# A change to a kernel

A Trainium2 kernel in raw Bass. Each change is traced through the code before it is run; then its result is given, and at the end why.

## The inputs

From the reference program:

~~~python
kernel_name = 'mk_flamingo_gated_d1_seqx_r4_68bb3c'
~~~

The reference program's inputs, by name, type and shape:

~~~text
x: float32 [16, 112, 512]
ctx_512: float32 [16, 375, 128]
g_xattn: float32 [1]
g_ffn: float32 [1]
L0_xattn_Wq: float32 [2048, 512]
L0_xattn_w_kc_q: float32 [16, 128, 384]
L0_xattn_w_kc_kv: float32 [16, 128, 128]
L0_xattn_W_qr: float32 [16, 384, 64]
L0_xattn_W_kr: float32 [16, 128, 64]
L0_xattn_Wo: float32 [512, 2048]
L0_ffn_gate_w: float32 [64, 512]
L0_ffn_gu_w: float32 [64, 256, 512]
L0_ffn_dp_w: float32 [64, 512, 128]
L0_ffn_sh_gate_w: float32 [128, 512]
L0_ffn_sh_up_w: float32 [128, 512]
L0_ffn_sh_down_w: float32 [512, 128]
L0_ffn_sh_gate1_w: float32 [1, 512]
~~~

## The kernel

This version passes the check below. Parts that the changes do not touch are left out, as marked.

~~~python
from contextlib import ExitStack
import numpy as np
import concourse.bass as bass
from concourse import mybir
F32 = mybir.dt.float32
F32R = mybir.dt.float32r
I32 = mybir.dt.int32
U32 = mybir.dt.uint32
ALU = mybir.AluOpType
ACT = mybir.ActivationFunctionType
AX_X = mybir.AxisListType.X
B, S, C = 16, 112, 512
L, D = 375, 128
H, K, Q, R = 16, 128, 384, 64
E, I, TOP = 64, 128, 8
EPS = 1e-5
P = 128
CJ = C // P
# ... lines 19 to 23 left out
GB = 4
# ... lines 25 to 31 left out
TILES = [(rows, n) for places, rows, n in KINDS for _ in range(places)]
CAPS = [rows * n for rows, n in TILES]
# ... lines 34 to 38 left out
ID_AT, W_AT, TO_AT, RW = C, C + 2 * TOP, C + 3 * TOP, C + 4 * TOP
# ... lines 40 to 46 left out
def shape_constants():
# ... lines 48 to 56 left out
    return {
        "c_cos_q": qt(cq), "c_sin_q": qt(sr), "c_cos_k": lt(ck), "c_sin_k": lt(skn),
        "c_ident": np.eye(P, dtype=np.float32),
# ... lines 60 to 62 left out
        "c_minus_half": np.full((P, 1), -0.5, np.float32),
# ... lines 64 to 93 left out
NROWS = 3
# ... lines 95 to 98 left out
NF, NO, NX, NW, NV, NP = 3, 4, 8, 2, 4, 4
# ... lines 100 to 177 left out
def x_bank(b):
    return 4 + b if b < GB else 7
# ... lines 180 to 196 left out
def build(nc, a, out):
    with ExitStack() as ctx:
# ... lines 199 to 202 left out
        bank = [ctx.enter_context(nc.psum_tensor(f"bank{i}", [P, 512], F32)) for i in range(8)]
# ... lines 204 to 206 left out
        v_dram = nc.dram_tensor("v_dram", [H, 2, D, C], F32).ap()
        xn2_dram = nc.dram_tensor("xn2_dram", [B * S, C], F32).ap()
        slot_rows = nc.dram_tensor("slot_rows", [E * SPAN, RW], F32).ap()
        parts = nc.dram_tensor("parts", [SPARE + YR, C], F32).ap()
        base = nc.dram_tensor("base", [B * S, C], F32).ap()
# ... lines 212 to 215 left out
        ident = kept("ident", [P, P])
        before = kept("before", [S, S])
# ... lines 218 to 234 left out
        minus_half = kept("minus_half", [P, 1])
# ... lines 236 to 239 left out
        shared_out = kept("shared_out", [I, C])
# ... lines 241 to 247 left out
        with ExitStack() as late_ctx:
            v_late = [[late_ctx.enter_context(nc.sbuf_tensor(f"v_late{h}{p}", [D, C], F32R)) for p in "hl"]
                      for h in V_LATE_WEIGHTS]
        with ExitStack() as fill_ctx:
            blank = fill_ctx.enter_context(nc.sbuf_tensor("blank", [TR, RW], F32))
            early_rows = [fill_ctx.enter_context(nc.sbuf_tensor(f"early_rows{i}", [S, RW], F32)) for i in range(2)]
# ... lines 254 to 259 left out
        v_w = [[sb(f"v_w{i}{p}", [D, C], F32R) for p in "hl"] for i in range(2)]
        with ExitStack() as wo_ctx:
            wo = [wo_ctx.enter_context(nc.sbuf_tensor(f"wo{i}", [K, C], F32)) for i in range(NO)]
        v_w += [[sb(f"v_w{i}{p}", [D, C], F32R) for p in "hl"] for i in range(2, NV)]
        with ExitStack() as late_ctx:
            v_late += [[late_ctx.enter_context(nc.sbuf_tensor(f"v_late{h}{p}", [D, C], F32R)) for p in "hl"]
                       for h in V_LATE_TOKENS]
        xn_t = [sb(f"xn_t{p}", [P, CJ, GB, S], F32R) for p in "hl"]
        x_sb = [sb(f"x_sb{i}", [S, C]) for i in range(NX)]
# ... lines 269 to 275 left out
        row_inv = sb("row_inv", [P, NP])
        xn1 = [sb(f"xn1{i}", [S, C]) for i in range(2)]
        rows = [sb(f"rows{i}", [S, RW]) for i in range(NROWS)] + early_rows
        xn2_t = sb("xn2_t", [P, CJ, S])
        ln_stats = [sb(f"ln_stats{i}", [S, 16]) for i in range(GB + 1)]
        left = sb("left", [S, E])
        mask = sb("mask", [S, E])
        rank_sb = sb("rank_sb", [S, E])
        scratch_e = sb("scratch_e", [S, TOP, E])
        top = sb("top", [S, TOP])
        top_i = sb("top_i", [S, TOP], U32)
        raised = sb("raised", [S, TOP])
        place = sb("place", [S, TOP])
        pos_i = [sb(f"pos_i{i}", [S, TOP], I32) for i in range(NROWS + 2)]
        small = sb("small", [S, 8])
        with ExitStack() as turn_ctx:
            def turn_sb(name, shape, dt=F32):
                return turn_ctx.enter_context(nc.sbuf_tensor(name, shape, dt))
            q_hk = [[turn_sb(f"q_hk{i}{p}", [K, GT], F32R) for p in "hl"] for i in range(2)]
            q_rope = [turn_sb(f"q_rope{i}", [QW, QC, GT]) for i in range(2)]
            q_sin = turn_sb("q_sin", [QW, QC, GT])
            w_m = [turn_sb(f"w_m{i}", [R, Q + D]) for i in range(NF)]
# ... lines 298 to 303 stand in the diff
        with ExitStack() as expert_ctx:
            def expert_sb(name, shape, dt=F32):
                return expert_ctx.enter_context(nc.sbuf_tensor(name, shape, dt))
            w_ex = [expert_sb(f"w_ex{i}", [P, CJ * 2 * I + C]) for i in range(NE)]
            w_gu = [w[:, 0:CJ * 2 * I].rearrange("p (j i) -> p j i", j=CJ) for w in w_ex]
            w_dp = [w[:, CJ * 2 * I:] for w in w_ex]
            w_gu_s = [[expert_sb(f"w_gu_s{i}{p}", [P, CJ, 2 * I], F32R) for p in "hl"] for i in range(2)]
            w_dp_s = [[expert_sb(f"w_dp_s{i}{p}", [I, C], F32R) for p in "hl"] for i in range(3)]
            xg_t = [[expert_sb(f"xg_t{i}{p}", [P, CJ * CAP], F32R) for p in "hl"] for i in range(2)]
            e_tanh = [expert_sb(f"e_tanh{i}", [I, CAP]) for i in range(2)]
            e_half = [expert_sb(f"e_half{i}", [I, CAP]) for i in range(2)]
            e_inner = [expert_sb(f"e_inner{i}", [I, CAP]) for i in range(2)]
            e_inner_s = [[expert_sb(f"e_inner_s{i}{p}", [I, CAP], F32R) for p in "hl"] for i in range(2)]
        p_in = [kept(f"p_in{i}", [P, KY, C]) for i in range(NC)]
        p_sum = [kept(f"p_sum{i}", [P, C]) for i in range(NC)]
        l_xt = kept("l_xt", [P, CJ, TR])
        sh_t = [kept(f"sh_t{i}", [P, I]) for i in range(2)]
        sh_v = [kept(f"sh_v{i}", [P, I]) for i in range(2)]
        x_g = [kept(f"x_g{i}", [P, 3, RW]) for i in range(3)]
        xs_t = [kept(f"xs_t{i}", [P, CJ, P]) for i in range(2)]
        y_sb = [[kept(f"y_sb{i}{t}", [P, C]) for t in range(3)] for i in range(NY)]
        late_tiles = [[kept(f"{n}{i}", [P, C]) for n in ("xs_late", "base_late")] for i in range(EARLY_TILES, CT)]
# ... lines 326 to 331 left out
        early_base = [kept(f"base_early{i}", [P, C]) for i in range(EARLY_TILES)]
# ... lines 333 to 337 left out
        early_xs = [kept(f"xs_early{i}", [P, C]) for i in range(EARLY_TILES)]
# ... lines 339 to 342 left out
        s_first, s_const, s_late, s_zero = sem("s_first"), sem("s_const"), sem("s_late"), sem("s_zero")
        s_const_k = sem("s_const_k")
        s_tanh, s_pad = sem("s_tanh"), sem("s_pad")
        s_wm_ld = [sem(f"s_wm_ld{i}") for i in range(NF)]
        s_m, s_m_copy, s_m_st = sem("s_m"), sem("s_m_copy"), [sem(f"s_m_st{i}") for i in range(NW)]
# ... lines 348 to 350 left out
        s_x = [sem(f"s_x{i}") for i in range(NX)]
# ... lines 352 to 357 left out
        s_bn1, s_rs1, s_nm1 = sem("s_bn1"), sem("s_rs1"), sem("s_nm1")
# ... lines 359 to 388 left out
        lp = {n: sem(f"s_loop_{n}") for n in ("load", "found", "own", "next", "to", "rows", "turn", "turned",
# ... lines 390 to 393 left out
        s_p_out, p_out_from = s_x[:NC], 16 * B // NX
# ... lines 395 to 400 left out
                eng.wait_ge(s_base_st[i], 16 * GB * (NG // 2))
        def wait_rows_put(eng):
            for x in range(E - NY, E):
                eng.wait_ge(s_put[x % NY], 16 * rows_put(x))
        def take(eng, name, value=1):
            eng.wait_ge(lp[name], value)
            eng.sem_clear(lp[name])
        def behind_loop(eng, body):
            eng.wait_ge(s_rounds, 10)
            n = eng.value_load(rounds[0:1, 0:1], min_val=0, max_val=-(-(B * S - min(CAPS)) // TR))
            with eng.If(n > 0):
                wait_rows_put(eng)
                with eng.Fori(0, n) as r:
                    with eng.Fori(0, E) as x:
                        body(eng, r, x)
        def load_slots(eng, x):
            e = eng.value_load(order[0:1, x:x + 1], min_val=0, max_val=E - 1)
            size, n = TILES[x]
            if x >= NXE:
                eng.wait_ge(s_et, FIRST[x - NXE + 1])
                eng.wait_ge(s_own, 3 * (x - NXE) + 1)
            eng.dma_start(x_g[x % NXE][0:size, 0:n, :], slot_rows.rearrange("(e m) w -> e m w", m=SPAN)
# ... lines 423 to 430 stand in the diff
                sp.dma_start(x_sb[b % NX][:], a["x"][b * S:(b + 1) * S, :]).then_inc(s_x[b % NX], 16)
            def load_wq(n):
                if n < H:
                    if n >= NW:
                        sp.wait_ge(s_wq_lo, n - NW + 1)
                    sp.dma_start(wq[n % NW][:], a["w_q"][n]).then_inc(s_wq_ld[n % NW], 16)
            def load_wcq(n):
                if n < H:
                    if n >= NW:
                        sp.wait_ge(s_wcq_lo, n - NW + 1)
                    sp.dma_start(wcq[n % NW][:], a["w_cq"][n]).then_inc(s_wcq_ld[n % NW], 16)
            def store_wq(n):
                if n < H:
                    sp.wait_ge(s_wq_hi, n + 1)
                    sp.wait_ge(s_wq_lo, n + 1)
                    for p in range(2):
                        sp.dma_start(wq_dram[n, p], wq_s[n % 2][p][:].bitcast(F32)).then_inc(s_wq_st[n % 2], 16)
            def store_wcq(n):
                if n < H:
                    sp.wait_ge(s_wcq_hi, n + 1)
                    sp.wait_ge(s_wcq_lo, n + 1)
                    for p in range(2):
# ... lines 453 to 469 left out
            def load_wm(h):
                if h < H:
                    if h >= NF:
                        sp.wait_ge(s_m, h - NF + 1)
                    sp.dma_start(w_m[h % NF][:], a["w_m"][h]).then_inc(s_wm_ld[h % NF], 16)
            def store_m(h):
                sp.wait_ge(s_m_copy, h + 1)
# ... lines 477 to 511 left out
                    sp.wait_ge(s_xn2_st[row_buffer(b)], 16)
                for h in V_LATE:
                    for p in range(2):
                        sp.dma_start(v_late[h - V_LATE[0]][p][:].bitcast(F32), v_dram[h, p]).then_inc(s_v_late, 16)
            def load_context(b):
                if b:
                    sp.wait_ge(s_krope, 6 * (b - 1) + 3)
                sp.dma_start(kv_raw[:], a["ctx"][b].rearrange("(j p) d -> p j d", p=LP)).then_inc(s_kv, 16)
            def load_base(i):
                for dst, src in ((xs, xn2_dram), (base_in, base)):
                    sp.dma_start(dst[i][:], src[i * P:(i + 1) * P, :]).then_inc(s_base_in, 16)
            def load_early():
                sp.wait_ge(s_o, NG * H)
                for i in range(NROWS + 2):
                    sp.wait_ge(s_xn2_st[i], 16 * max(row_uses(b) for b in range(EARLY_BATCHES) if row_buffer(b) == i))
                sp.wait_ge(s_base_st[0], 16 * 2 * GB)
                sp.wait_ge(s_base_st[1], 16 * GB)
                sp.dma_start(spare[:], a["c_spare"]).then_inc(s_spare, 16)
                for i in range(EARLY_TILES):
                    load_base(i)
            def finish(step, b):
                if step == "norm":
                    sp.wait_ge(s_nm2, b + 1)
# ... lines 535 to 545 stand in the diff
            load_wcq(1)
            for h in range(1, NF):
                load_wm(h)
            load_wq(NW)
            load_context(0)
            sp.dma_start(cos_k[:], a["c_cos_k"]).then_inc(s_const_k, 16)
            sp.dma_start(sin_k[:], a["c_sin_k"]).then_inc(s_const_k, 16)
            def load_late():
                sp.dma_start(gates[:, 0:1], a["g_xattn"].partition_broadcast(P)).then_inc(s_late, 16)
                sp.dma_start(gates[:, 1:2], a["g_ffn"].partition_broadcast(P)).then_inc(s_late, 16)
                for dst, src in ((before, "c_before"), (ones, "c_ones"), (expert, "c_expert"),
                                 (expert_entries, "c_expert_entries"), (own_row, "c_own_row"), (lower_first, "c_lower_first"),
                                 (lower_own, "c_lower_own"), (number, "c_number"), (caps, "c_caps"),
                                 (token_w, "token_w"), (shared_out, "shared_out")):
                    sp.dma_start(dst[:], a[src]).then_inc(s_late, 16)
            def fill_slots(n, tile):
                if n == 0:
                    sp.wait_ge(s_blank, 1)
                sp.wait_ge(s_score, tile)
                sp.dma_start(slot_rows[n * SPAN:n * SPAN + CAP, :].rearrange("(p t) w -> p t w", t=CAP // TR),
                             blank[:].unsqueeze(1).to_broadcast([TR, CAP // TR, RW])).then_inc(s_zero, 16)
            def passes(p):
                for h in range(H if p >= NG - 1 else H - NV):
                    load_v(p * H + h + NV)
            for g in range(NG):
                for h in range(H + 2):
                    if h < H:
# ... lines 573 to 583 left out
                        if g == 0:
                            if h:
                                store_m(h - 1)
                            load_wm(h + NF)
# ... lines 588 to 591 left out
                    if h == (H if g else X_AT):
                        for b in range((g + 1) * GB, min((g + 2) * GB, B)):
                            load_x(b)
# ... lines 595 to 659 left out
                take(eng, "stored")
            behind_loop(sp, body)
            wait_rows_put(sp)
            def load_parts(i):
                if i >= NC:
                    sp.wait_ge(s_p_pair, QC * NQ + i - NC + 1)
                sp.dma_start(p_in[i % NC][:], parts[SPARE + i * P * KY:SPARE + (i + 1) * P * KY, :].rearrange("(p k) c -> p k c", k=KY))\
                    .then_inc(s_p_in[i % NC], 16)
            for i in range(NC):
                load_parts(i)
            for i in range(CT):
                if i + NC < CT:
                    load_parts(i + NC)
                sp.wait_ge(s_p_sum, B + i + 1)
                sp.dma_start(out[i * P:(i + 1) * P, :], p_sum[i % NC][:]).then_inc(s_p_out[i % NC], 16)
            for i in range(NC):
                sp.wait_ge(s_p_out[i], p_out_from + 16 * len(range(i, CT, NC)))
        def tensor(pe):
            def products(out_ap, weights, moving, first, last):
                (wh, wl), (mh, ml) = weights, moving
                pe.matmul(out_ap, wh, mh, start=first, stop=False)
                pe.matmul(out_ap, wh, ml, start=False, stop=False)
                return pe.matmul(out_ap, wl, mh, start=False, stop=last)
            def turn_x(b):
                pe.wait_ge(s_nm1, b + 1)
                if b >= GB:
                    pe.wait_ge(s_kt_lo, b - GB + 1)
                    if b == GB:
                        pe.wait_ge(s_v_lo, H)
# ... lines 689 to 695 stand in the diff
                pe.wait_ge(s_krope, 6 * b + 4)
                if b == 0:
                    pe.wait_ge(s_v_lo, CONTEXT_AT - FOLD_AT)
                if b == 1:
                    pe.wait_ge(s_v_lo, H)
                if b + GB - 1 < B:
                    pe.wait_ge(s_xlow, b + GB)
                elif b == B - GB + 1:
                    pe.wait_ge(s_route, NR * (B - GB - LEFT[NG - 2]))
                else:
                    pe.wait_ge(s_kt_lo, b)
                for j in range(LJ):
                    m = pe.transpose(bank[7][:, j * LP:(j + 1) * LP], kv_full[:, j, :], ident[0:LP, 0:LP])
                m.then_inc(s_kt, 1)
            def project(g, h):
                n = g * H + h
                if g:
                    pe.wait_ge(s_wq_ld[n % 2], 16 * H // 2 + 32 * ((n - H) // 2 + 1))
                else:
                    pe.wait_ge(s_wq_hi, n + 1)
                    pe.wait_ge(s_wq_lo, n + 1)
                if h:
# ... lines 718 to 745 left out
            def fold_m(h):
                pe.wait_ge(s_wm_ld[h % NF], 16 * (h // NF + 1))
                if h:
                    pe.wait_ge(s_m_copy, h)
                for c in range(QC):
                    m = pe.matmul(bank[6][0:QW, c * D:(c + 1) * D], w_m[h % NF][:, c * QW:(c + 1) * QW],
                                  w_m[h % NF][:, Q:Q + D], start=True, stop=True)
                m.then_inc(s_m, 1)
# ... lines 754 to 760 left out
            def to_context(g, h):
# ... lines 762 to 764 left out
                else:
                    pe.wait_ge(s_m_copy, h + 1)
# ... lines 767 to 786 left out
            def turn_tile(b, t):
# ... lines 788 to 796 left out
                for j in range(LJ):
                    m = pe.transpose(bank[bk][0:LP, j * P:(j + 1) * P], prob[n % NP][:, j * LP:(j + 1) * LP], ident[:])
# ... lines 799 to 851 left out
            def finish(step, b):
                turned, logits, ranks = route_banks(b)
                if step == "turn":
# ... lines 855 to 866 left out
                    for j in range(CJ):
                        m = pe.transpose(bank[turned][:, j * S:(j + 1) * S], rows[row_buffer(b)][:, j * P:(j + 1) * P],
                                         ident[0:S, 0:S])
                    m.then_inc(s_x2tr, 1)
                if step == "router":
                    pe.wait_ge(s_x2t, b + 1)
                    if b in left_over(b // GB) and b < B - GB - LEFT[NG - 2]:
                        pe.wait_ge(s_ctx_lo, NBK * (b // GB + 2) * GB)
                    if 0 < b < B - GB and b not in left_over(b // GB):
                        pe.wait_ge(s_route, NR * (b - 1) + R_MASK)
                    if b in left_over(NG - 2):
                        pe.wait_ge(s_kt_lo, B)
                    for j in range(CJ):
                        m = pe.matmul(bank[logits][0:S, 0:E], xn2_t[:, j, :], token_w[:, j, 0:E],
                                      start=(j == 0), stop=(j == CJ - 1))
                    m.then_inc(s_token, 1)
                if step == "rank":
                    if b == held(NG)[0]:
                        pe.wait_ge(s_pt_lo, RT * B)
                    pe.wait_ge(s_route, NR * b + R_MASK)
                    pe.matmul(bank[ranks][0:S, 0:E], before[:], mask[:], start=True, stop=False)
                    pe.matmul(bank[ranks][0:S, 0:E], ones[:, 0:S], count[:], start=False, stop=True).then_inc(s_rank, 1)
                if step == "order":
                    pe.wait_ge(s_route, NR * b + R_COUNT)
                    pe.matmul(bank[6][0:E, 0:P], count[:], ones[:], start=True, stop=True)
                    pe.matmul(bank[6][0:E, P:P + E], ones[:, 0:E], count[:], start=True, stop=True).then_inc(s_total, 1)
# ... lines 893 to 898 stand in the diff
            for g in range(NG):
# ... lines 900 to 906 stand in the diff
                    if g == 0 and h == CONTEXT_AT:
                        turn_context(0)
                    for step, b in between(g, 2 * h):
                        finish(step, b)
                    for t in {H: (0,), H + 1: (1, 2)}.get(h, ()):
                        score_tile(g, g * GB, t)
                    if h >= 2:
                        to_context(g, h - 2)
                    if g == 0 and h >= FOLD_AT:
                        fold_v(h - FOLD_AT)
                    for step, b in between(g, 2 * h + 1):
                        finish(step, b)
                if g == 0:
                    pe.wait_ge(s_late, LATE_LOADED)
                for t in range(GB * RT + ALL_LAGS):
                    if EARLY_SCORES <= t < GB * RT:
                        score_tile(g, g * GB + t // RT, t % RT)
                    if g == NG - 1 and t == HALF:
                        for h in range(H):
                            out_head(NG - 1, h, "all")
                    if g == NG - 1 and LATE.get(t):
                        finish(*LATE.get(t))
# ... lines 929 to 938 left out
                    if t < GB * RT:
                        b, i = g * GB + t // RT, t % RT
                        if i == 7 and b + GB < B:
                            turn_x(b + GB)
# ... lines 943 to 952 left out
            def turn(x):
                size, tiles = TILES[x]
                pe.wait_ge(s_xg[x % NXE], 16 * (x // NXE + 1))
                for t in range(tiles):
# ... lines 957 to 959 left out
                    for j in range(CJ):
                        m = pe.transpose(bank[n % 3][:, j * size:(j + 1) * size], x_g[x % NXE][0:size, t, j * P:(j + 1) * P],
                                         ident[0:size, 0:size])
# ... lines 963 to 990 left out
            def body(eng, r, x):
                take(eng, "rows")
                for j in range(CJ):
                    m = eng.transpose(bank[0][:, j * TR:(j + 1) * TR], x_g[0][0:TR, 0, j * P:(j + 1) * P], ident[0:TR, 0:TR])
# ... lines 995 to 1005 left out
            def turn_base(i):
# ... lines 1007 to 1010 left out
                for j in range(CJ):
                    m = pe.transpose(bank[i % 2][:, j * P:(j + 1) * P], xs[i][:, j * P:(j + 1) * P], ident[:])
# ... lines 1013 to 1021 left out
            def shared_turn(i):
# ... lines 1023 to 1025 left out
                pe.transpose(bank[4][:, 0:P], sh_w[i % 2][:], ident[:]).then_inc(s_sh_tr, 1)
            def shared_down(i):
                pe.wait_ge(s_sh_wt, NQ + i + 1)
                if i >= 3:
                    pe.wait_ge(s_p_sum, B + i - 2)
                pe.matmul(bank[5 + i % 3][:], sh_wt[i % 2][:], shared_out[:], start=True, stop=False)
                pe.matmul(bank[5 + i % 3][:], ident[:], base_in[i][:], start=False, stop=True).then_inc(s_sh_out, 1)
            for i in range(CT + 2):
                if i < CT:
                    turn_base(i)
                if 1 <= i <= CT:
                    shared_in(i - 1)
                if i >= 2:
                    shared_turn(i - 2)
                    shared_down(i - 2)
        def vector(dve):
            def stats_x(b):
                dve.wait_ge(s_x[b % NX], 16 * (b // NX + 1))
                if b > GB:
                    dve.wait_ge(s_nm1, b)
                st = ln_stats[min(b, GB)]
                dve.bn_stats(st[:, 0:6], x_sb[b % NX][:]).then_inc(s_bn1, 1)
                dve.wait_ge(s_bn1, 2 * b + 1)
# ... lines 1049 to 1058 stand in the diff
                dve.tensor_tensor(xn_t[1][:, :, b % GB, :],
                                  bank[x_bank(b)][:, 0:CJ * S].rearrange("p (j s) -> p j s", j=CJ), xn_t[0][:, :, b % GB, :], ALU.subtract).then_inc(s_xlow, 1)
            def turn_context(b):
                high, low = kv_t[b % 2]
                dve.wait_ge(s_kt_hi, b + 1)
                dve.tensor_tensor(low[:, 0:L], bank[7][:, 0:L], high[:, 0:L], ALU.subtract).then_inc(s_kt_lo, 1)
            def project(n):
                high, low = q_hk[n % 2]
                dve.wait_ge(s_hk_hi, n + 1)
                dve.tensor_tensor(low[:], bank[0][:, 0:GT], high[:], ALU.subtract).then_inc(s_hk_lo, 1)
            def split_wcq(n):
                high, low = wcq_s[n % 2]
                dve.wait_ge(s_wcq_hi, n + 1)
                dve.tensor_tensor(low[:], wcq[n % NW][:], high[:], ALU.subtract).then_inc(s_wcq_lo, 1)
            def fold_v(h):
                high, low = v_w[h % 2]
                dve.wait_ge(s_v_hi, h + 1)
                dve.tensor_tensor(low[:], bank[7][:], high[:], ALU.subtract).then_inc(s_v_lo, 1)
            def latent(n):
                rope, half = q_rope[n % 2], QW // 2
                for c in range(QC):
                    m = QC * n + c
                    other = (1, 0, 2)[c]
# ... lines 1082 to 1089 left out
                    dve.tensor_tensor(rope[:, c, :].rearrange("p (b s) -> p b s", b=GB), src,
                                      cos_q[:, c, :].unsqueeze(1).to_broadcast([QW, GB, S]), ALU.mult).then_inc(s_rope, 1)
                    for at, to, size in ((0, 0, QW),) if c < 2 else ((0, half, half), (half, 0, half)):
                        table = sin_q[at:at + size, other, :].unsqueeze(1).to_broadcast([size, GB, S])
                        dve.tensor_tensor(q_sin[to:to + size, other, :].rearrange("p (b s) -> p b s", b=GB),
                                          src[at:at + size], table, ALU.mult).then_inc(s_rope, 1)
            def to_context(n):
                h = n % H
                dve.wait_ge(s_qd_hi, n + 1)
                dve.tensor_tensor(q_t[1][:, :, h, :], bank[5][:, 0:GT].rearrange("p (b s) -> p b s", b=GB),
                                  q_t[0][:, :, h, :], ALU.subtract).then_inc(s_qd_lo, 1)
# ... lines 1101 to 1113 left out
            def normalise(n):
                i = n % NP
                if SCALED[n][0] == "dve":
                    dve.wait_ge(s_inv, n + 1)
                    dve.tensor_scalar(prob[i][:], prob[i][:], row_inv[:, i:i + 1], None, ALU.mult)\
                       .then_inc(s_scaled["dve"], 1)
            def split_low(b, t):
# ... lines 1121 to 1123 left out
                dve.tensor_tensor(low, bank[3 + n % 2][0:LP, 0:LJ * P].rearrange("p (j r) -> p j r", j=LJ), high,
                                  ALU.subtract).then_inc(s_pt_lo, 1)
            def keep_context(b, blk):
                n, width = b * NBK + blk, min(TB, RT - TB * blk) * P
                dve.wait_ge(s_ctx_hi, n + 1)
                dve.tensor_tensor(q_rows(1, b, blk * TB * P, width), bank[5 + n % 2][:, 0:width],
                                  q_rows(0, b, blk * TB * P, width), ALU.subtract).then_inc(s_ctx_lo, 1)
            def stats_x2(b):
                st = ln_stats[b % GB]
# ... lines 1133 to 1135 left out
                dve.bn_stats(st[:, 0:6], x_sb[b % NX][:]).then_inc(s_bn2, 1)
                dve.wait_ge(s_bn2, 2 * b + 1)
                dve.bn_aggr(st[:, 6:8], st[:, 0:6]).then_inc(s_bn2, 1)
# ... lines 1139 to 1144 left out
            def keep_x2(b):
                x = x_sb[b % NX]
# ... lines 1147 to 1152 left out
                dve.scalar_tensor_tensor(x[:], bank[out_bank(b)][0:S, :], tanh_g[0:S, 0:1], x[:], ALU.mult, ALU.add)\
                   .then_inc(s_x2, 1)
            def choose(b):
                at, lg = NR * b, bank[route_banks(b)[1]][0:S, 0:E]
                row = rows[row_buffer(b)]
# ... lines 1158 to 1169 left out
                dve.tensor_scalar(small[:, 0:1], top[:, 0:1], -1.0, None, ALU.mult).then_inc(s_route, 1)
# ... lines 1171 to 1177 left out
                dve.tensor_tensor(small[:, 3:4], small[:, 2:3], tanh_g[0:S, 1:2], ALU.mult).then_inc(s_route, 1)
                dve.wait_ge(s_route, at + R_EACH + 2)
                dve.tensor_scalar(row[:, W_AT:TO_AT], raised[:], small[:, 3:4], None, ALU.mult).then_inc(s_route, 1)
                dve.tensor_scalar(row[:, TO_AT:RW], own_row[:], float(b * S * KY), None, ALU.add).then_inc(s_route, 1)
            def put_in_place(b):
# ... lines 1183 to 1186 left out
                dve.tensor_tensor(scratch_e[:], scratch_e[:], rank_sb[:].unsqueeze(1).to_broadcast([S, TOP, E]), ALU.mult)\
# ... lines 1188 to 1193 left out
            def finish(step, b):
# ... lines 1195 to 1198 left out
                if step == "norm":
                    st = ln_stats[b % GB]
                    i, earlier = row_buffer(b), row_before(b)
                    if earlier is not None:
                        dve.wait_ge(s_x2tr, earlier + 1)
                        dve.wait_ge(s_xn2_st[i], 16 * row_uses(earlier))
                        dve.wait_ge(s_slots[i], 16 * TOP * row_uses(earlier))
                    dve.wait_ge(s_rs2, 2 * (b + 1))
                    dve.tensor_scalar(rows[i][:, 0:C], x_sb[b % NX][:], st[:, 6:7], st[:, 0:1], ALU.subtract, ALU.mult)\
                       .then_inc(s_nm2, 1)
                if step == "choose":
                    choose(b)
                if step == "place":
                    put_in_place(b)
                if step == "order":
                    dve.wait_ge(s_total, 1)
                    dve.tensor_copy(total[:], bank[6][0:E, 0:P]).then_inc(s_ranked, 1)
                    dve.tensor_tensor(key_own[:], bank[6][0:E, 0:1], lower_own[:], ALU.add).then_inc(s_ranked, 1)
                    dve.tensor_tensor(key[:], bank[6][0:E, P:P + E], lower_first[:], ALU.add).then_inc(s_ranked, 1)
                    dve.wait_ge(s_ranked, 3)
                    dve.tensor_scalar(left[0:E, :], key[:], key_own[:], 0.0, ALU.is_gt, ALU.add, accum_out=place_of[:])\
                       .then_inc(s_ranked, 1)
                    dve.wait_ge(s_ranked, 4)
                    dve.tensor_scalar(at_place[:], expert[0:E, :], place_of[:], None, ALU.is_equal).then_inc(s_ranked, 1)
# ... lines 1223 to 1240 stand in the diff
                        project(g * H + h)
                    if g == 0 and h < H:
                        split_wcq(h)
                    if g == 0 and h > FOLD_AT:
                        fold_v(h - FOLD_AT - 1)
                    if 1 <= h <= H:
                        latent(g * H + h - 1)
                    if g == 0 and h == CONTEXT_AT:
                        turn_context(0)
                    if h == H + 1:
                        for t in range(EARLY_SCORES):
                            score_tile(g * GB * RT + t)
                        for t in range(EARLY_SCORES):
                            reciprocals(g * GB * RT + t)
                    if h >= 2:
                        to_context(g * H + h - 2)
                    for slot in (2 * h, 2 * h + 1):
                        for step, b in between(g, slot):
                            finish(step, b)
                if g == 0:
                    fold_v(H - 1)
                    dve.wait_ge(s_late, LATE_LOADED)
                for t in range(GB * RT + ALL_LAGS):
# ... lines 1264 to 1282 left out
                    if t < GB * RT:
# ... lines 1284 to 1286 left out
                        if b + GB < B:
                            if i == 2:
                                stats_x(b + GB)
                            if i == 5:
                                norm_x(b + GB)
                            if i == 7:
                                turn_x(b + GB)
# ... lines 1294 to 1299 left out
            dve.tensor_tensor(excess[:], bank[7][0:1, E:2 * E], caps[:], ALU.subtract).then_inc(s_rounds, 1)
            dve.wait_ge(s_rounds, 1)
            dve.tensor_scalar(excess[:], excess[:], (TR - 1) / 2, 1.0 / TR, ALU.add, ALU.mult).then_inc(s_rounds, 1)
# ... lines 1303 to 1310 left out
            def turn(x):
                size, tiles = TILES[x]
                high, low = (t[:, 0:CJ * CAPS[x]].rearrange("p (j t) -> p j t", j=CJ) for t in xg_t[x % 2])
                for t in range(tiles):
                    n, part = FIRST[x] + t, slice(t * size, (t + 1) * size)
                    dve.wait_ge(s_et_a, n + 1)
                    dve.tensor_tensor(low[:, :, part], bank[n % 3][:, 0:CJ * size].rearrange("p (j t) -> p j t", j=CJ),
                                      high[:, :, part], ALU.subtract).then_inc(s_et_v, 1)
            def split_expert(x):
                high, low = w_gu_s[x % 2]
                dve.wait_ge(s_ws_a, 2 * x + 1)
                dve.tensor_tensor(low[:], w_gu[x % NE][:], high[:], ALU.subtract).then_inc(s_ws_v, 1)
                high, low = w_dp_s[x % 3]
                dve.wait_ge(s_ws_a, 2 * x + 2)
                dve.tensor_tensor(low[:], w_dp[x % NE][:], high[:], ALU.subtract).then_inc(s_ws_v, 1)
            def inner(x):
# ... lines 1327 to 1330 left out
                dve.scalar_tensor_tensor(half, e_tanh[i][:, 0:cap], 1.0, bank[3][:, 0:cap], ALU.add, ALU.mult)\
# ... lines 1332 to 1334 left out
                dve.scalar_tensor_tensor(both, half, 0.5, bank[4][:, 0:cap], ALU.mult, ALU.mult).then_inc(s_inner, 1)
# ... lines 1336 to 1340 left out
                dve.tensor_tensor(low, both, high, ALU.subtract).then_inc(s_inner, 1)
            def find_own(x):
# ... lines 1343 to 1351 left out
                dve.scalar_tensor_tensor(found[0:size, 0:n, :], row[:, :, ID_AT:W_AT], order_f[0:size, x:x + 1],
                                         row[:, :, W_AT:RW], ALU.is_equal, ALU.mult).then_inc(s_own, 1)
# ... lines 1354 to 1365 left out
            dve.tensor_scalar(l_first, bank[7][0:1, 0:E], float(SPAN), None, ALU.mult).then_inc(s_rounds, 1)
# ... lines 1367 to 1377 left out
            def body(eng, r, x):
                row, at_x = x_g[0][0:TR, 0, :], bass.ds(x, 1)
                take(eng, "load", 32)
                eng.scalar_tensor_tensor(found[0:TR, 0, :], row[:, ID_AT:W_AT], order_f[0:TR, at_x], row[:, W_AT:RW],
                                         ALU.is_equal, ALU.mult).then_inc(lp["found"], 1)
# ... lines 1383 to 1392 left out
                eng.nop().then_inc(lp["rows"], 1)
                take(eng, "tanh")
                eng.scalar_tensor_tensor(e_half[0][:, 0:TR], e_tanh[0][:, 0:TR], 1.0, bank[2][:, 0:TR], ALU.add,
                                         ALU.mult).then_inc(lp["half"], 1)
                take(eng, "half")
                eng.scalar_tensor_tensor(e_inner[0][:, 0:TR], e_half[0][:, 0:TR], 0.5, bank[3][:, 0:TR], ALU.mult,
                                         ALU.mult).then_inc(lp["inner"], 1)
            behind_loop(dve, body)
            def shared_product(i):
# ... lines 1402 to 1404 left out
                dve.scalar_tensor_tensor(weight[:, 1:2], weight[:, 0:1], 1.0, tanh_quarter[:], ALU.add, ALU.mult)\
                   .then_inc(s_sh_v, 1)
                dve.scalar_tensor_tensor(sh_v[i % 2][:], sh_t[i % 2][:], 1.0, gate, ALU.add, ALU.mult).then_inc(s_sh_v, 1)
# ... lines 1408 to 1410 left out
                dve.scalar_tensor_tensor(sh_w[i % 2][:], sh_v[i % 2][:], weight[:, 1:2], up, ALU.mult, ALU.mult)\
# ... lines 1412 to 1424 left out
            dve.tensor_scalar(tanh_quarter[:], tanh_g[:, 1:2], 0.25, None, ALU.mult).then_inc(s_pad, 1)
# ... lines 1426 to 1433 left out
        def scalar(act):
            def turn_x(b):
                act.wait_ge(s_xt, b + 1)
                if b >= GB:
                    act.wait_ge(s_qp, b // GB * H)
                act.activation(xn_t[0][:, :, b % GB, :],
                               bank[x_bank(b)][:, 0:CJ * S].rearrange("p (j s) -> p j s", j=CJ), ACT.Copy).then_inc(s_xhi, 1)
# ... lines 1441 to 1476 left out
            def fold_m(h):
                act.wait_ge(s_m, h + 1)
                if h >= NW:
                    act.wait_ge(s_qd, h - NW + 1)
                    act.wait_ge(s_m_st[h % NW], 16 * (h // NW))
                act.activation(m_w[h % NW][:], bank[6][0:QW, 0:QC * D].rearrange("p (c d) -> p c d", d=D), ACT.Copy)\
                   .then_inc(s_m_copy, 1)
# ... lines 1484 to 1501 left out
                    act.wait_ge(s_ctx, blk - 1)
                act.activation(prob_t[blk % 2][0][:, :, (t % TB) * P:(t % TB + 1) * P],
                               bank[3 + n % 2][0:LP, 0:LJ * P].rearrange("p (j r) -> p j r", j=LJ), ACT.Copy)\
                   .then_inc(s_pt_hi, 1)
            def keep_context(b, blk):
                n, width = b * NBK + blk, min(TB, RT - TB * blk) * P
                act.wait_ge(s_ctx, n + 1)
                act.activation(q_rows(0, b, blk * TB * P, width), bank[5 + n % 2][:, 0:width], ACT.Copy)\
                   .then_inc(s_ctx_hi, 1)
            def fold_v(h):
                act.wait_ge(s_vf, h + 1)
                if h >= 2:
                    act.wait_ge(s_v_st[h % 2], 32 * (h // 2))
                act.activation(v_w[h % 2][0][:], bank[7][:], ACT.Copy).then_inc(s_v_hi, 1)
            def finish(step, b):
                if step == "turn":
                    act.wait_ge(s_x2tr, b + 1)
                    if b:
                        act.wait_ge(s_token, b)
                    act.activation(xn2_t[:], bank[route_banks(b)[0]][:, 0:CJ * S].rearrange("p (j s) -> p j s", j=CJ),
                                   ACT.Copy).then_inc(s_x2t, 1)
                if step == "choose":
# ... lines 1524 to 1529 stand in the diff
            for g in range(NG):
                for h in range(H + 2):
                    if h < H:
# ... lines 1533 to 1539 stand in the diff
                    if g == 0 and h == CONTEXT_AT:
                        turn_context(0)
                    for step, b in between(g, 2 * h):
                        finish(step, b)
                    if h == H + 1:
                        for t in range(EARLY_SCORES):
                            exponentials(g * GB * RT + t)
                    if h >= 2:
                        to_context(g * H + h - 2)
                    if g == 0 and h >= FOLD_AT:
                        fold_v(h - FOLD_AT)
                    for step, b in between(g, 2 * h + 1):
                        finish(step, b)
                if g == 0:
                    act.wait_ge(s_late, LATE_LOADED)
                    act.activation(tanh_g[:], gates[:], ACT.Tanh).then_inc(s_tanh, 1)
                for t in range(GB * RT + ALL_LAGS):
                    n = g * GB * RT + t
                    if g == NG - 1 and t == HALF:
                        for b in held(NG - 1):
                            finish("turn", b)
                            finish("choose", b)
                    if g == NG - 1 and LATE.get(t):
# ... lines 1563 to 1572 left out
                    if t < GB * RT:
                        b, i = g * GB + t // RT, t % RT
                        if i == 7 and b + GB < B:
                            turn_x(b + GB)
# ... lines 1577 to 1666 left out
        def gpsimd(pool):
            def spread(st, s_bn, s_rs, b):
                pool.wait_ge(s_bn, 2 * (b + 1))
                pool.tensor_scalar(st[:, 0:1], st[:, 7:8], EPS, None, ALU.add).then_inc(s_rs, 1)
                pool.wait_ge(s_rs, 2 * b + 1)
                pool.tensor_tensor(st[:, 0:1], st[:, 0:1], minus_half[0:S, :], ALU.pow).then_inc(s_rs, 1)
            def split_wq(n):
                if n < H:
                    high, low = wq_s[n % 2]
                    pool.wait_ge(s_wq_hi, n + 1)
                    pool.tensor_tensor(low[:], wq[n % NW][:], high[:], ALU.subtract).then_inc(s_wq_lo, 1)
            def rope_context(b, step):
                hd = D // 2
                if step == "cos":
# ... lines 1681 to 1686 left out
                    pool.tensor_tensor(kv_full[:], kv_raw[:], cos_k[:], ALU.mult).then_inc(s_krope, 1)
                if step == "sin left":
                    pool.tensor_tensor(kv_tmp[:, :, 0:hd], kv_raw[:, :, hd:D], sin_k[:, :, 0:hd], ALU.mult).then_inc(s_krope, 1)
                if step == "sin right":
                    pool.tensor_tensor(kv_tmp[:, :, hd:D], kv_raw[:, :, 0:hd], sin_k[:, :, hd:D], ALU.mult).then_inc(s_krope, 1)
# ... lines 1692 to 1694 left out
                if step == "low":
                    high, low = kv_r[b % 2]
                    pool.wait_ge(s_krope, 6 * b + 5)
                    pool.tensor_tensor(low[:], kv_full[:], high[:], ALU.subtract).then_inc(s_krope, 1)
# ... lines 1699 to 1703 left out
            def normalise(n):
                i = n % NP
                if SCALED[n][0] == "pool":
                    pool.wait_ge(s_inv, n + 1)
                    pool.tensor_tensor(prob[i][:], prob[i][:], row_inv[:, i:i + 1].to_broadcast([P, L]), ALU.mult)\
# ... lines 1709 to 1713 left out
            def finish(step, b):
                if step == "stats":
                    spread(ln_stats[b % GB], s_bn2, s_rs2, b)
                for k in SCATTERS.get(step, ()):
# ... lines 1718 to 1721 left out
                    pool.indirect_dma_start(slot_rows, bass.IndirectOffsetOnAxis(ap=pos_i[i][:, k:k + 1], axis=0),
                                            rows[i][:], None).then_inc(s_slots[i], 16)
            pool.wait_ge(s_first, 32)
# ... lines 1725 to 1801 left out
def lay_out(x, ctx_512, g_xattn, g_ffn, L0_xattn_Wq, L0_xattn_w_kc_q, L0_xattn_w_kc_kv, L0_xattn_W_qr, L0_xattn_W_kr,
# ... lines 1803 to 1805 left out
    arrays = {
        "x": np.asarray(x).reshape(B * S, C),
# ... lines 1808 to 1811 left out
        "w_m": np.concatenate([np.asarray(L0_xattn_W_qr).transpose(0, 2, 1)[:, :, PERM],
                               np.asarray(L0_xattn_W_kr).transpose(0, 2, 1)], axis=2),
        "w_kv": np.asarray(L0_xattn_w_kc_kv),
        "w_o": np.asarray(L0_xattn_Wo).reshape(C, H, K).transpose(1, 2, 0),
# ... lines 1816 to 1823 left out
def kernel(**inputs):
# ... lines 1825 to 1830 left out
    out = nc.dram_tensor("out", [B * S, C], F32, kind="ExternalOutput").ap()
    build(nc, aps, out)
    r = _run(nc, [{f"in_{n}": v for n, v in arrays.items()}], core_ids=[0])
    return np.asarray(r.results[0]["out"]).reshape(B, S, C)
~~~

## The check

Each version is built for the chip and then run in the instruction-level simulator with its race detector on. The run must end, and the outputs must be finite and agree with the reference within bounds. A version can fail by a data race, a semaphore race, a deadlock, NaN or inf, wrong values, a read of memory that it has not written, or a refusal by the build. The simulator fills memory that was never written with NaN and refuses most reads of bytes that still belong to an earlier tile.

## Change 1, to the kernel above

~~~diff
--- before.py
+++ after.py
@@ -298,6 +298,8 @@
         prob = [sb(f"prob{i}", [P, L]) for i in range(NP)]
         prob_t = [[sb(f"prob_t{i}{p}", [LP, LJ, TB * P], F32R) for p in "hl"] for i in range(2)]
         q_t = [sb(f"q_t{p}", [D, GB, H, S], F32R) for p in "hl"]
+        def xn1_of(b):
+            return rows[b - 2][:, 0:C] if 2 <= b < GB else xn1[b % 2][:]
         def q_rows(part, b, at, width):
             return q_t[part][:, b % GB, :, :].rearrange("d h s -> d (h s)")[:, at:at + width]
         att_ctx.close()
@@ -423,8 +425,6 @@
                          [bass.ds(e, 1), 0:size * n, :].rearrange("one (p t) w -> p (one t) w", t=n))\
                 .then_inc(s_xg[x % NXE], 16)
         def sync(sp):
-            sp.dma_start(ident[:], a["c_ident"]).then_inc(s_first, 16)
-            sp.dma_start(minus_half[:], a["c_minus_half"]).then_inc(s_first, 16)
             def load_x(b):
                 if b >= NX:
                     sp.wait_ge(s_base_st[b // GB % 2], 16 * GB * (b // NX))
@@ -535,11 +535,12 @@
                     i = row_buffer(b)
                     sp.dma_start(xn2_dram[b * S:(b + 1) * S, :], rows[i][:, 0:C]).then_inc(s_xn2_st[i], 16)
                     sp.dma_start(base[b * S:(b + 1) * S, :], x_sb[b % NX][:]).then_inc(s_base_st[b // GB % 2], 16)
-            for b in range(GB):
-                load_x(b)
+            load_x(0)
+            load_x(2)
+            sp.dma_start(minus_half[:], a["c_minus_half"]).then_inc(s_first, 16)
+            sp.dma_start(ident[:], a["c_ident"]).then_inc(s_first, 16)
             load_wq(0)
             load_wcq(0)
-            load_wm(0)
             sp.dma_start(cos_q[:], a["c_cos_q"]).then_inc(s_const, 16)
             sp.dma_start(sin_q[:], a["c_sin_q"]).then_inc(s_const, 16)
             load_wq(1)
@@ -689,7 +690,7 @@
                     if b % GB == 0 and b > GB:
                         pe.wait_ge(s_route, NR * (b - GB - LEFT[b // GB - 2]))
                 for j in range(CJ):
-                    m = pe.transpose(bank[x_bank(b)][:, j * S:(j + 1) * S], xn1[b % 2][:, j * P:(j + 1) * P],
+                    m = pe.transpose(bank[x_bank(b)][:, j * S:(j + 1) * S], xn1_of(b)[:, j * P:(j + 1) * P],
                                      ident[0:S, 0:S])
                 m.then_inc(s_xt, 1)
             def turn_context(b):
@@ -893,6 +894,7 @@
                     pe.wait_ge(s_ranked, 5)
                     pe.matmul(bank[7][:, 0:E], number[:], at_place[:], start=True, stop=True)
                     pe.matmul(bank[7][:, E:2 * E], total[:], at_place[:], start=True, stop=True).then_inc(s_total, 1)
+            fold_m(0)
             pe.wait_ge(s_first, 32)
             for b in range(GB):
                 turn_x(b)
@@ -900,7 +902,7 @@
                 for h in range(H + 2):
                     if h < H:
                         project(g, h)
-                    if g == 0 and h < H:
+                    if g == 0 and 1 <= h < H:
                         fold_m(h)
                     if 1 <= h <= H:
                         latent(g, h - 1)
@@ -1049,10 +1051,10 @@
                 dve.bn_aggr(st[:, 6:8], st[:, 0:6]).then_inc(s_bn1, 1)
             def norm_x(b):
                 st = ln_stats[min(b, GB)]
-                if b >= 2:
+                if b >= GB:
                     dve.wait_ge(s_xt, b - 1)
                 dve.wait_ge(s_rs1, 2 * (b + 1))
-                dve.tensor_scalar(xn1[b % 2][:], x_sb[b % NX][:], st[:, 6:7], st[:, 0:1], ALU.subtract, ALU.mult)\
+                dve.tensor_scalar(xn1_of(b), x_sb[b % NX][:], st[:, 6:7], st[:, 0:1], ALU.subtract, ALU.mult)\
                    .then_inc(s_nm1, 1)
             def turn_x(b):
                 dve.wait_ge(s_xhi, b + 1)
@@ -1223,18 +1225,16 @@
                     dve.wait_ge(s_total, 2)
                     dve.tensor_copy(order[:], bank[7][0:1, 0:E]).then_inc(s_order, 1)
                     dve.tensor_copy(order_f[:], bank[7][:, 0:E]).then_inc(s_order, 1)
+            for b in range(GB):
+                stats_x(b)
+            for b in range(GB):
+                norm_x(b)
+            for b in range(GB):
+                turn_x(b)
             dve.wait_ge(s_first, 32)
             for part in (*kv_t[0], *kv_t[1]):
                 dve.tensor_scalar(part[:, L:L + 1], ident[:, 0:1], 0.0, None, ALU.mult).then_inc(s_pad, 1)
             dve.memset(count[:], 0.0).then_inc(s_pad, 1)
-            for b in range(GB):
-                stats_x(b)
-            norm_x(0)
-            norm_x(1)
-            for b in range(GB):
-                turn_x(b)
-                if b + 2 < GB:
-                    norm_x(b + 2)
             for g in range(NG):
                 for h in range(H + 2):
                     if h < H:
@@ -1524,6 +1524,10 @@
                     act.wait_ge(s_route, NR * b + R_SHIFT)
                     act.activation(raised[:], top[:], ACT.Exp, bias=small[:, 0:1], accum_out=small[:, 1:2])\
                        .then_inc(s_weigh, 1)
+            for b in (1, 3):
+                act.dma_start(x_sb[b][:], a["x"][b * S:(b + 1) * S, :]).then_inc(s_x[b], 16)
+            act.dma_start(w_m[0][:], a["w_m"][0]).then_inc(s_wm_ld[0], 16)
+            fold_m(0)
             split_wq(0)
             for b in range(GB):
                 turn_x(b)
@@ -1533,7 +1537,7 @@
                         split_wq(g * H + h + 1)
                         split_wcq(g * H + h)
                         project(g * H + h)
-                    if g == 0 and h < H:
+                    if g == 0 and 1 <= h < H:
                         fold_m(h)
                     if g == 0 and h == CONTEXT_AT - 1:
                         high_context(0)
~~~

### Trace

1. The hunks in order.
- Hunk 1 adds `xn1_of(b)`. Batches 2 and 3 now use `rows[0]`, `rows[1]` columns 0:C; all others use `xn1[b % 2]`.
- Hunk 2 removes the two constant loads (`ident`, `minus_half`, `s_first`) from the head of `sync`.
- Hunk 3 has sync load x 0 and 2 and then the two constants. The x 1 and 3 loads and `load_wm(0)` go from this queue.
- Hunk 4 makes the transpose in PE `turn_x` read `xn1_of(b)`.
- Hunk 5 puts PE `fold_m(0)` before the `s_first` wait and the four `turn_x` calls; it touches `w_m[0]`, bank 6 and `s_m`.
- Hunk 6 starts the in-loop PE `fold_m` at h = 1.
- Hunk 7 changes DVE `norm_x`: the `s_xt` wait applies only from b = GB, and the output is `xn1_of(b)`.
- Hunk 8 regroups the DVE prologue as all stats, all norms, all lows, then the pad writes and `count`.
- Hunk 9 has ACT issue x 1, x 3 and `w_m[0]`, then run `fold_m(0)` before `split_wq(0)`.
- Hunk 10 starts the in-loop ACT `fold_m` at h = 1.

2. Hunk 1, operands. `rows` are [S, RW] F32 tensors with RW = 512 + 32 = 544, so `rows[0][:, 0:C]` is [112, 512], the shape of `xn1`. For b = 2 and 3 the index is 0 and 1. `rows` is built before the function, and the slice `[:, j*P:(j+1)*P]` lies inside it. The writer is DVE `norm_x(b)` and the reader is PE `turn_x(b)`, which waits `s_nm1 >= b + 1`. The write therefore precedes the read under the same name.

3. Could the later `rows[0]` write in `finish("norm", 2)` overtake PE's read of batch 2? For a first use, `earlier` is None and no wait guards it. DVE has by then passed its own prologue `turn_x(2)` and `turn_x(3)`, with `dve.wait_ge(s_xhi, b + 1)`. ACT raised `s_xhi` after `act.wait_ge(s_xt, b + 1)`, and `s_xt` is raised by the last transpose of the batch. The chain PE, ACT, DVE orders the read before the write, so this one closes.

4. Hunks 2 and 3, constants. `s_first` still reaches 32 from two DMAs. Pool waits `s_first` 32 before using `minus_half`. PE waits 32 before the first transpose with `ident`, and DVE waits 32 before reading `ident[:, 0:1]`. The added `fold_m(0)` uses only `w_m`, so its place before that wait does no harm to constants.

5. x loads. `s_x[0]` to `s_x[3]` each receive one +16, and `stats_x(b)` waits 16 on its own semaphore. The next use of `s_x[1]` is batch 9, whose load waits on `s_base_st`, behind a store of the first group's x. Two issuing engines thus never have increments in flight together there. The Trainium skill's DMA page asks for one semaphore per in-flight slot, and that still holds.

6. `w_m[0]`. ACT's DMA raises `s_wm_ld[0]` to 16; PE `fold_m(0)` waits `16 * (0 // 3 + 1)` = 16. The next load into the slot is `load_wm(3)` with `sp.wait_ge(s_m, 1)`. The data and its reuse are ordered.

7. Hunk 7. Does dropping the `s_xt` wait for b = 2, 3 expose a buffer? `xn1[0]` is written by b = 0 and next by b = 4, where `dve.wait_ge(s_xt, 3)` still applies. Batches 2 and 3 have fresh buffers. No wait is missing.

8. Hunk 8, progress. DVE runs four stats, then norms waiting `s_rs1` 2, 4, 6, 8, which pool supplies from `s_bn1` and `s_first`. It then waits `s_xhi` 1 to 4. PE reaches `turn_x` after `fold_m(0)`, which waits only for ACT's DMA, and ACT issues that DMA before its own wait on `s_m`. No cycle appears.

9. Hunk 5, banks. `x_bank(b)` is `4 + b if b < GB`, so batches 0 to 3 use banks 4, 5, 6, 7. PE `fold_m(0)` writes `bank[6][0:QW, c * D:(c + 1) * D]` for the QC chunks. ACT `fold_m(0)` reads `bank[6][0:QW, 0:QC * D]` into `m_w[0]` and then raises `s_m_copy` to 1. PE `turn_x(2)` writes `bank[x_bank(2)]` = bank 6, columns 0 to 4·112 = 448, over all 128 partitions. The same bytes are involved.

10. Question: what keeps PE's `turn_x(2)` from writing bank 6 until ACT has copied it? PE's instructions after `fold_m(0)` are the wait `s_first >= 32`, then `turn_x(0)` with `s_nm1 >= 1`, `turn_x(1)` with `s_nm1 >= 2`, and `turn_x(2)` with `s_nm1 >= 3`. The other waits in that function sit under `if b >= GB` or `b > GB`, so none applies to b = 2. `s_m_copy` is awaited in PE `fold_m` only `if h`, which is h = 1, after the prologue.

11. Is there an indirect path? `s_nm1` reaching 3 needs DVE `norm_x(2)`. That needs `s_rs1 >= 6` from pool, which needs `s_bn1 >= 6` from DVE's stats and `s_x`. With DVE now running every norm before any `turn_x`, none of it waits on `s_xhi`. The only ACT contribution is the DMA of x 1 and 3, issued ahead of `act.wait_ge(s_m, 1)` and the copy. An instruction issued before the copy carries no news of its completion. `s_first` comes from sync. So nothing orders ACT's read of bank 6 before PE's transposes.

12. In the earlier version `fold_m(0)` came after `project(0, 0)`, once all four x batches had gone through the prologue, and the next bank 6 write waited on `s_m_copy`. Moving it ahead puts a reader of bank 6 beside a new writer. The PSUM page of the Trainium skill warns that a TensorE write and a ScalarE read on one bank and quadrant at once raise a collision, and says to guard by bank with semaphores. The guard here is absent.

13. Could PE's program order or ACT's order save it? PE orders its own two writes only. ACT's copy precedes ACT's `turn_x(2)` read, but that read is on the consumer side and does not hold back PE's write. The suspicion is confirmed.

14. Hunks 6 and 10. PE and ACT each skip h = 0 in the loop, so `s_m` and `s_m_copy` keep one increment per head. `fold_m(1)` waits `s_m_copy >= 1`. Counts agree with `store_m(0)` waiting 1.

15. Weighing. The new row buffers, x loads and constants close. The first fault is the unordered pair on bank 6: ACT's `fold_m(0)` copy against PE's `turn_x(2)` transposes. It is missing on every schedule as an ordering, even where timing makes the copy finish first, so a race detector should report it. Wrong values or a hang would be secondary. The forecast is a data race on bank 6.

Verdict before the run: it fails with a data race (chance of passing: 5 in 100).

### Result

The version failed with a data race.

~~~text
PsumBankConflict: PSUM bank conflict (core 0): PE WRITE(bank6) and the earlier Activation READ(bank6) both use PSUM bank 6, partitions 0-31, and nothing orders them: the earlier instruction is Activation instruction #4 and engine PE is only synchronized with Activation instructions through #0.
Prior Instruction I-18617 : ACT Activation wait:S[s_m]>=1 out=[dt.float32@m_w0_set:[[384, 128], [1, 384]]] in=[dt.float32@bank6_set:[[512, 128], [1, 384]], 0, 1, 0] func=ActivationFunctionType.Copy  update:S[s_m_copy]++1
Current Instruction I-2489 :  PE Matmult wait:S[s_nm1]>=3 out=[dt.float32@bank6_set:[[512, 128], [1, 112]]] in=[dt.float32@ident_set:[[128, 112], [1, 112]], dt.float32@rows0_set:[[544, 112], [1, 128]]] start_tensor_calc=True stop_tensor_calc=True is_transpose=True tile_size=(128, 128) tile_position=(0, 0) 
~~~

## Trying a fix

Steps 9 to 11 found this. The Activation read is ACT's `fold_m(0)` copy to `m_w0`, raising `s_m_copy`; the PE write is `turn_x(2)`, waiting only `s_nm1 >= 3`. A PE wait on `s_m_copy >= 1` before `turn_x(2)` is needed; batches 0 and 1 use other banks.

~~~diff
--- before.py
+++ after.py
@@ -898,4 +898,6 @@
             pe.wait_ge(s_first, 32)
             for b in range(GB):
+                if x_bank(b) == 6:
+                    pe.wait_ge(s_m_copy, 1)
                 turn_x(b)
             for g in range(NG):
~~~

The copy raises `s_m_copy` on completion, so the wait orders ACT's bank 6 read before PE's first transpose into it. ACT's copy needs only its own `w_m[0]` load and PE's earlier `fold_m(0)`, so no cycle arises. No increment is added, and no count or space changes. What remains is a second fault hidden behind the first, in the left-out waits of `project` or the uses of `s_pad`; the printed lines show none. Chance of passing: 88 in 100.

The patched version passed the check.

The pass confirms that the wait removes the reported conflict and that no other fault shows in the simulator; the patched version was not run on a chip. The patch cures the fault. It gives up the overlap of ACT's copy with PE's transposes of batches 2 and 3. A wait straight after PE's `fold_m(0)` would also order them, but would hold batches 0 and 1 too. The hunks moving loads and buffers were not tested alone.

## Why change 1 failed

The deciding rule is that an instruction of another engine that reuses a PSUM bank in the same quadrant has to be ordered after the completion of the instruction that still uses it, by a direct wait or by a chain of waits. It comes from the message and from the Trainium skill's PSUM page, where a TensorE write and a ScalarE read on one bank and quadrant at once raise `PSUM_COLLISION`. In the kernel before the change PE's `fold_m(0)` stood after the whole prologue, so batch 2's transposes had no earlier copy to wait for. On a chip, harm is likely if the two overlap, or if the write lands before the copy reads (not run).

The trace in hindsight. Steps 9 to 11 decided it, and they hold: both uses of bank 6, and no `s_m_copy` wait before `turn_x(2)`. Step 12's "the next bank 6 write waited on `s_m_copy`" rests on `if h:` in PE `fold_m`; other writers of bank 6 may lie in left-out lines. The result settles the ordering doubt; the patched version's pass leaves the row buffers and moved loads unobjected in the simulator.

To carry over. When a PSUM producer and its evacuation are moved earlier, list every other writer of that bank in the new neighbourhood and check that the next one is ordered after the evacuation's completion, by a wait on its semaphore or by a chain of waits that passes through an instruction ordered after it.
